# A change to a kernel

A Trainium2 kernel in raw Bass. Each change is traced through the code before it is run; then its result is given, and at the end why.

## The inputs

The reference program's inputs, by name, type and shape:

~~~text
x: float32 [6250, 256]
src: int32 [100000]
dst: int32 [100000]
L0_gnn_Wsrc: float32 [256, 256]
L0_gnn_bsrc: float32 [256]
L0_gnn_Wdst: float32 [256, 256]
L0_gnn_bdst: float32 [256]
L0_gnn_Wval: float32 [256, 256]
L0_gnn_bval: float32 [256]
L0_gnn_attn: float32 [1, 8, 32]
L0_mix_kln_weight: float32 [8, 1, 32]
L0_mix_kln_bias: float32 [8, 1, 32]
L0_mix_vln_weight: float32 [8, 1, 32]
L0_mix_vln_bias: float32 [8, 1, 32]
L0_ffn_Wr: float32 [256, 8]
L0_ffn_br: float32 [8]
L0_ffn_W1: float32 [8, 256, 512]
L0_ffn_b1: float32 [8, 512]
L0_ffn_W2: float32 [8, 512, 256]
L0_ffn_b2: float32 [8, 256]
L0_ffn_gamma: float32 [256]
L0_ffn_beta: float32 [256]
~~~

## The kernel

This version passes the check below. Parts that the changes do not touch are left out, as marked.

~~~python
import concourse.bass as bass
from concourse import mybir
from concourse.alu_op_type import AluOpType as ALU
from contextlib import ExitStack
FP32 = mybir.dt.float32
I32 = mybir.dt.int32
U32 = mybir.dt.uint32
I16 = mybir.dt.int16
ACT = mybir.ActivationFunctionType
AX = mybir.AxisListType
N_NODES, N_EDGES, D, HEADS, EXPERTS, FF = 6250, 100000, 256, 8, 8, 512
P = 128
HC = D // HEADS
NT = -(-N_NODES // P)
NP = NT * P
G = 7
NG = NT // G
CHUNKS = P // HEADS
BLOCKS = -(-N_EDGES // (CHUNKS * P))
ET = CHUNKS * BLOCKS
EP = ET * P
CE = BLOCKS * P
U = 16
H = 4
# ... lines 25 to 27 left out
MSG = D + HEADS
PAD_NODE = NP - 1
FAR = 1e37
LN_EPS, MIX_EPS = 1e-5, 1e-5
# ... lines 32 to 35 left out
C_IDENT, C_BLOCK, C_IOTA = 0, P, 2 * P
# ... lines 37 to 40 left out
C_END = C_ONE + 1
# ... lines 42 to 45 left out
class Steps:
    def __init__(self, eng, sem):
        self.eng, self.sem, self.base, self.k, self.i, self.n = eng, sem, 0, 0, None, 0
    def done(self, ins):
        ins.then_inc(self.sem, 1)
        self.k += 1
    def value(self):
        return self.base + self.k if self.i is None else self.i * self.n + (self.base + self.k)
    def link(self, ins):
        self.done(ins)
        self.eng.wait_ge(self.sem, self.value())
    def enter(self, i, n, first):
        self.base, self.k, self.i, self.n = self.base + self.k - first * n, 0, i, n
    def leave(self, last):
        assert self.k == self.n, (self.k, self.n)
        self.base, self.k, self.i = self.base + last * self.n, 0, None
def gps_layer(nc, a, out, dram):
    ctx = ExitStack()
    with ctx:
        def sb(stack, name, shape, dt=FP32):
            return stack.enter_context(nc.sbuf_tensor(name, shape, dt))
        def sem(name):
            return ctx.enter_context(nc.semaphore(name))
        r1 = sb(ctx, "r1", [P, NT * D + 2])
        r2 = sb(ctx, "r2", [P, NT * MSG])
        r3 = sb(ctx, "r3", [P, NT * D])
        const = sb(ctx, "const", [P, C_END])
        rows = sb(ctx, "rows", [P, 3 * D])
        bank01 = ctx.enter_context(nc.psum_tensor("bank01", [P, 2, 512], FP32))
        bank = [bank01[:, 0, :], bank01[:, 1, :]] + [
            ctx.enter_context(nc.psum_tensor(f"bank{i}", [P, 512], FP32)) for i in range(2, 8)]
        ident = const[:, C_IDENT:C_IDENT + P]
        tiles = lambda r: r[:, 0:NT * D].rearrange("p (t d) -> p t d", d=D)
        X, XT_ALL, FDST = tiles(r1), tiles(r2), tiles(r3)
        unsorted = sb(ctx, "unsorted", [1, 1], I32)
        node_phase(nc, ctx, sb, sem, a, dram, X, XT_ALL, FDST, r2, unsorted, const, rows, bank, ident)
        sort_phase(nc, ctx, sb, sem, a, dram, r1, r2, unsorted, const)
        scores = r1[:, 0:ET * HEADS]
        weights = r1[:, ET * HEADS:2 * ET * HEADS]
# ... lines 85 to 92 stand in the diff
        stats = sb(loc, "stats", [P, G, 6])
        aggr = sb(loc, "aggr", [P, G, 2])
        mv = sb(loc, "mv", [P, NT, 2])
        rs = sb(loc, "rs", [P, 4, NT])
        xn = sb(loc, "xn", [P, G, D])
# ... lines 98 to 101 left out
        small = sb(loc, "small", [P, 3, G * HEADS])
# ... lines 103 to 108 left out
        x_loaded, stats_done = sem("x_loaded"), sem("stats_done")
        x_in, w_in, ones_set = sem("x_in"), sem("w_in"), sem("ones_set")
        dve_a, dve_b = sem("dve_a"), sem("dve_b")
        rstd_sq = sem("rstd_sq")
        var_ready = sem("var_ready")
# ... lines 114 to 121 left out
        h_rows = dram["h"].rearrange("(t p) d -> p t d", p=P)
        base_rows = dram["base"].rearrange("(t p) d -> p t d", p=P)
        srow, scol = sem("srow"), sem("scol")
        mu = lambda t: mv[:, bass.ds(t, 1), 0:1].rearrange("p a b -> p (a b)")
        col = lambda k, t: rs[:, k, bass.ds(t, 1)]
# ... lines 127 to 130 left out
        with nc.Block() as block:
            @block.sync
            def _(sp):
                sp.dma_start(line[:, :], a["dst_line"]).then_inc(line_in, 16)
                sp.dma_start(wcat[:, :, :], a["wcat"]).then_inc(w_in, 16)
                sp.dma_start(const[:, :], a["const"]).then_inc(w_in, 16)
                sp.dma_start(rows[:, :], a["proj_bias"].partition_broadcast(P)).then_inc(w_in, 16)
                with sp.Fori(0, NG) as g:
                    sp.dma_start(X[:, bass.ds(g * G, G), :], x_rows[:, bass.ds(g * G, G), :]).then_inc(x_in, 16)
                    sp.wait_ge(x_in, g * 16 + 16)
                    sp.sem_inc(x_loaded, 1)
                for name in TABLES:
                    sp.dma_start(dram["t_" + name], a[name]).then_inc(tables_out, 16)
                sp.wait_ge(tables_out, 16 * len(TABLES))
            @block.gpsimd
            def _(pool):
                pool.memset(z[:, :, :, P:P + 1], 1.0).then_inc(ones_set, 1)
            @block.vector
            def _(dve):
# ... lines 150 to 154 left out
                with dve.Fori(0, NG) as g:
# ... lines 156 to 160 left out
                    dve.sem_inc(stats_done, 1)
# ... lines 162 to 167 left out
                dve.tensor_scalar(rs[:, 0, :], var, LN_EPS, None, ALU.add).then_inc(var_ready, 1)
# ... lines 169 to 172 left out
                dve.tensor_scalar(rs[:, 3, :], rs[:, 3, :], LN_EPS, None, ALU.add).then_inc(var_ready, 1)
# ... lines 174 to 178 left out
            def _(pe):
                pe.wait_ge(fall, 2)
                pe.wait_ge(w_in, 48)
                pe.matmul(bank[0][0:1, 0:1], most, const[0:LINES, C_ONE:C_ONE + 1], start=True, stop=True
                          ).then_inc(fall_sum, 1)
            @block.scalar
            def _(act):
                act.wait_ge(var_ready, 1)
                act.activation(rs[:, 2, :], rs[:, 0, :], ACT.Sqrt).then_inc(rstd_sq, 1)
                act.wait_ge(var_ready, 2)
                act.activation(rs[:, 2, :], rs[:, 3, :], ACT.Sqrt).then_inc(rstd_sq, 1)
# ... lines 190 to 192 left out
        with nc.Block() as block:
            @block.vector
            def _(dve):
                st = Steps(dve, dve_b)
                def evac(g, us):
                    for u in us:
# ... lines 199 to 203 left out
                        dve.scalar_tensor_tensor(pj[:, s, :], b[0][:, :], col(1, g * G + u), rows[:, 0:2 * D],
                                                 ALU.mult, ALU.add).then_inc(pj_ready, 1)
                        dve.scalar_tensor_tensor(FDST[:, bass.ds(g * G + u, 1), :].rearrange("p a d -> p (a d)"),
                                                 b[1][:, 0:D], col(1, g * G + u), rows[:, 2 * D:3 * D],
                                                 ALU.mult, ALU.add).then_inc(proj_done, 1)
                def group(g, before):
                    first = isinstance(g, int) and g == 0
# ... lines 211 to 213 left out
                    for u in range(G):
                        t = g * G + u
                        dve.tensor_scalar(xn[:, u, :], X[:, bass.ds(t, 1), :].rearrange("p a d -> p (a d)"),
                                          mu(t), col(0, t), ALU.subtract, ALU.mult).then_inc(xn_ready, 1)
# ... lines 218 to 223 left out
                    dve.scalar_tensor_tensor(heads(dz), bc(small[:, 0, :]), -1.0 / HC, heads(xn),
                                             ALU.mult, ALU.add).then_inc(dz_ready, 1)
                    before(range(4, 6))
                    dve.wait_ge(sq_ready, g + 1)
                    dve.tensor_reduce(small[:, 1, :], heads(sq), AX.X, ALU.add).then_inc(ss_ready, 1)
# ... lines 229 to 250 left out
            def _(act):
                def group(g):
                    first = isinstance(g, int) and g == 0
# ... lines 254 to 273 left out
            def _(pool):
                with pool.Fori(0, NG) as g:
                    pool.wait_ge(xt_ready, g * 4 + 4)
                    pool.tensor_copy(XT_ALL[:, bass.ds(g * G, G), :], xt[:, :, :]).then_inc(xt_kept, 1)
            @block.tensor
            def _(pe):
# ... lines 280 to 286 left out
                def group(g, before):
                    first = isinstance(g, int) and g == 0
# ... lines 289 to 339 left out
            def _(sp):
                sp.dma_start(kvw[:, :], a["mix_rows"].partition_broadcast(P)).then_inc(kvin, 16)
                sp.dma_start(kvc[:, :], a["mix_cols"]).then_inc(kvin, 16)
                with sp.Fori(0, NG) as g:
                    sp.wait_ge(base_ready, g * G + G)
                    sp.dma_start(base_rows[:, bass.ds(g * G, G), :], hst[:, :, :]).then_inc(base_stored, 16)
                sp.wait_ge(base_stored, NG * 16)
# ... lines 347 to 368 left out
                def group(g):
                    if not isinstance(g, int):
                        dve.wait_ge(base_stored, g * 16)
                    for u in range(G):
                        dve.wait_ge(mix_in_psum, g * G + (u + 1))
                        dve.tensor_tensor(hst[:, u, :], bank[2 + u % 4][:, 0:D],
                                          X[:, bass.ds(g * G + u, 1), :].rearrange("p a d -> p (a d)"),
                                          ALU.add).then_inc(base_ready, 1)
# ... lines 377 to 380 left out
            def _(act):
                act.activation(xt[:, :, :], XT_ALL[:, 0:G, :], ACT.Copy).then_inc(xt_again, 1)
                with act.Fori(1, NG) as g:
                    act.wait_ge(mix_in_psum, g * G)
                    act.activation(xt[:, :, :], XT_ALL[:, bass.ds(g * G, G), :], ACT.Copy).then_inc(xt_again, 1)
# ... lines 386 to 391 left out
                def group(g):
                    pe.wait_ge(xt_again, g + 1)
                    for u in range(G):
                        if not (isinstance(g, int) and u < 4):
                            pe.wait_ge(base_ready, g * G + reuse(u, 4))
                        for f in range(2):
                            last = pe.matmul(bank[2 + u % 4][:, f * P:(f + 1) * P], xt[:, u, f * P:(f + 1) * P],
                                             kv[:, f, :], start=True, stop=True)
                        last.then_inc(mix_in_psum, 1)
# ... lines 401 to 421 left out
def sort_phase(nc, ctx, sb, sem, a, dram, r1, r2, unsorted, const):
    with ExitStack() as loc:
        dst = sb(loc, "so_dst", [P, ET], I32)
        src = sb(loc, "so_src", [P, ET], I32)
# ... lines 426 to 527 left out
def score_phase(nc, ctx, sb, sem, a, dram, FDST, scores, r2, const, rows, bank, ident):
    with ExitStack() as loc:
        src = sb(loc, "src", [P, ET], I32)
# ... lines 531 to 553 left out
            def _(sp):
                sp.dma_start(src[:, :], dram["t_src_t"]).then_inc(in_s, 16)
                sp.dma_start(dline[:, :], dram["t_dst_line"][:, 1:1 + LW]).then_inc(in_s, 16)
                sp.dma_start(dlast[0:1, :], dram["t_dst_last"]).then_inc(in_s, 16)
                sp.dma_start(attn[:, 0:D], a["attn"].partition_broadcast(P)).then_inc(in_s, 16)
                sp.dma_start(attn[:, D:2 * D], a["attn"].partition_broadcast(P)).then_inc(in_s, 16)
                sp.wait_ge(d16, 1)
                sp.dma_start(d16_line, dline16[:, :]).then_inc(d16_out, 16)
                sp.wait_ge(d16_out, 16)
            @block.vector
            def _(dve):
                dve.wait_ge(in_s, 80)
                dve.tensor_copy(dline16[:, :], dline[:, :]).then_inc(d16, 1)
                dve.tensor_scalar(dlast[0:1, :], dlast[0:1, :], 7, None, ALU.arith_shift_right).then_inc(dl, 1)
        def dtile(eng, s):
            return eng.value_load(dlast[0:1, bass.ds(s, 1)], min_val=0, max_val=NT - 1)
        with nc.Block() as block:
            @block.gpsimd
            def _(pool):
                def rnd(i):
                    first = isinstance(i, int)
# ... lines 575 to 589 left out
            def _(sp):
                def rnd(i):
                    first = isinstance(i, int)
# ... lines 593 to 657 left out
            def _(pe):
# ... lines 659 to 661 left out
                def rnd(i):
                    first = isinstance(i, int)
                    for q in range(Q):
# ... lines 665 to 669 left out
                        def pair(d, start, k):
                            pe.wait_ge(oht_ready, d + (s + 1))
                            for u in us:
                                ins = pe.matmul(dest(u), oht[:, hf, k, (u % H) * P:(u % H + 1) * P],
# ... lines 674 to 703 left out
def softmax_phase(nc, ctx, sb, sem, dram, r2, r3, scores, r1, bank, ident, weights):
    with ExitStack() as loc:
# ... lines 706 to 711 left out
        sc = r3[:, 0:CE]
# ... lines 713 to 721 left out
            def _(sp):
                for h in range(HEADS):
                    sp.dma_start(dst_c[h * CHUNKS:(h + 1) * CHUNKS, :], dram["t_dst_chunks"]).then_inc(in_c, 16)
            @block.scalar
            def _(act):
                def group(g):
                    if not isinstance(g, int):
                        act.wait_ge(tin, g * 2)
                    for u in range(G):
                        act.activation(stage[:, u, :].rearrange("p (h j) -> p h j", h=HEADS),
                                       sc4[:, bass.ds(g * G + u, 1), :, :].rearrange("p a h j -> p (a h) j"),
                                       ACT.Copy).then_inc(staged, 1)
                group(0)
                with act.Fori(1, NG) as g:
                    group(g)
            @block.tensor
            def _(pe):
                def group(g):
                    for k in range(2):
                        if not isinstance(g, int):
                            pe.wait_ge(tout, g * 2 + (k - 1))
                        n = 4 - k
                        pe.wait_ge(staged, g * G + (4 * k + n))
                        for u in range(n):
                            last = pe.transpose(bank[k][:, u * P:(u + 1) * P], stage[:, 4 * k + u, :], ident)
                        last.then_inc(tin, 1)
# ... lines 748 to 796 left out
        with nc.Block() as block:
            @block.vector
            def _(dve):
                def group(g):
                    if not isinstance(g, int):
                        dve.wait_ge(wps, g * 2)
                    sl = bass.ds(g * G * P, G * P)
                    dve.tensor_tensor(stage[:, :, :].rearrange("p u q -> p (u q)"), sc[:, sl], top[:, sl],
                                      ALU.subtract).then_inc(sub, 1)
                    for k in range(2):
                        n = 4 - k
                        dve.wait_ge(wps, g * 2 + (k + 1))
                        for u in range(n):
                            ins = dve.tensor_copy(
                                w4[:, bass.ds(g * G + 4 * k + u, 1), :, :].rearrange("p a h j -> p (a h) j"),
                                bank[k][:, u * P:(u + 1) * P].rearrange("p (h j) -> p h j", h=HEADS))
                        ins.then_inc(wev, 1)
# ... lines 814 to 817 left out
            def _(act):
                def group(g):
                    act.wait_ge(sub, g + 1)
                    if not isinstance(g, int):
                        act.wait_ge(wps, g * 2)
                    act.activation(stage2[:, :, :], stage[:, :, :], ACT.Exp).then_inc(ex, 1)
                group(0)
                with act.Fori(1, NG) as g:
                    group(g)
            @block.tensor
            def _(pe):
                def group(g):
                    pe.wait_ge(ex, g + 1)
                    for k in range(2):
                        if not isinstance(g, int):
                            pe.wait_ge(wev, g * 2 + (k - 1))
                        for u in range(4 - k):
                            last = pe.transpose(bank[k][:, u * P:(u + 1) * P], stage2[:, 4 * k + u, :], ident)
                        last.then_inc(wps, 1)
                group(0)
                with pe.Fori(1, NG) as g:
                    group(g)
def message_phase(nc, ctx, sb, sem, a, dram, weights, r2, r3, const, bank01):
    with ExitStack() as loc:
# ... lines 842 to 848 left out
        acc = r2[:, :].rearrange("p (t m) -> p t m", m=MSG)
# ... lines 850 to 856 left out
        with nc.Block() as block:
            @block.sync
            def _(sp):
                sp.dma_start(dst[:, :], dram["t_dst_t"]).then_inc(in_m, 16)
                sp.dma_start(dlast[0:1, :], dram["t_dst_last"]).then_inc(in_m, 16)
            @block.vector
            def _(dve):
                dve.wait_ge(in_m, 32)
                dve.tensor_copy(dstf[:, :], dst[:, :])
                dve.memset(zero[:, :], 0.0)
                dve.memset(msg[:, :, :], 0.0)
                dve.tensor_scalar(dlast[0:1, :], dlast[0:1, :], 7, None, ALU.arith_shift_right).then_inc(dl2, 1)
        def dtile(eng, s):
            return eng.value_load(dlast[0:1, bass.ds(s, 1)], min_val=0, max_val=NT - 1)
        with nc.Block() as block:
            @block.sync
            def _(sp):
                def rnd(i):
                    for q in range(Q):
                        if not isinstance(i, int):
                            sp.wait_ge(msg_ready, i * Q + (q + 1 - Q))
                        sp.dma_start(fv[:, q * H:q * H + H, :],
                                     fv_rows[:, bass.ds(i * U + q * H, H), :]).then_inc(fv_in[q], 16)
                rnd(0)
                with sp.Fori(1, ROUNDS) as i:
                    rnd(i)
            @block.scalar
            def _(act):
                cur = act.alloc_register("cur_s2a")
                act.reg_mov(cur, 0)
                with act.Fori(0, ROUNDS) as i:
                    for q in range(Q):
# ... lines 889 to 891 left out
                        act.activation(msg[:, q % 2 * H:q % 2 * H + H, D:MSG],
                                       weights[:, bass.ds(s * H * HEADS, H * HEADS)].rearrange(
                                           "p (u h) -> p u h", h=HEADS), ACT.Copy).then_inc(wcol, 1)
                        def extra_pair(d):
                            act.wait_ge(oh_used, d + s)
                            act.activation(acc[:, bass.ds(d - 1, 1), :].rearrange("p a m -> p (a m)"),
                                           sums(d - 1), ACT.Copy).then_inc(flushed, 1)
                        pair_loop(act, cur, None, last, lambda d: None, extra_pair)
                act.wait_ge(oh_used, ET // H + NT - 1)
                act.activation(acc[:, NT - 1, :], sums(NT - 1), ACT.Copy).then_inc(flushed, 1)
            @block.vector
            def _(dve):
# ... lines 904 to 906 left out
                def rnd(i):
                    first = isinstance(i, int)
                    for q in range(Q):
# ... lines 910 to 913 left out
                        if q >= 2 or not first:
                            dve.wait_ge(oh_used, dve.snap(prev, min_val=0, max_val=NT - 1) + (s - 1))
                        wt = weights[:, bass.ds(s * H * HEADS, H * HEADS)].rearrange(
                            "p (u h) -> p u h", h=HEADS).unsqueeze(3).to_broadcast([P, H, HEADS, HC])
                        dve.tensor_tensor(msg[:, us, 0:D].rearrange("p u (h c) -> p u h c", c=HC),
                                          fv[:, q * H:q * H + H, :].rearrange("p u (h c) -> p u h c", c=HC), wt,
                                          ALU.mult).then_inc(msg_ready, 1)
# ... lines 921 to 935 left out
            def _(pe):
# ... lines 937 to 939 left out
                with pe.Fori(0, ROUNDS) as i:
                    for q in range(Q):
# ... lines 942 to 944 left out
                        def pair(d, start, k):
                            pe.wait_ge(oh_ready, d + (s + 1))
                            for u in range(H):
                                ins = pe.matmul(sums(d), oh[:, hf, k, u, :], msg[:, hf * H + u, :],
                                                start=start and u == 0, stop=True, skip_group_check=True)
                            ins.then_inc(oh_used, 1)
                        def extra_pair(d):
# ... lines 952 to 1007 stand in the diff
    with ExitStack() as loc:
        stats = sb(loc, "stats_f", [P, G, 6])
        aggr = sb(loc, "aggr_f", [P, G, 2])
        mv = sb(loc, "mv_f", [P, NT, 2])
        rs = sb(loc, "rs_f", [P, 2, NT])
        wr = sb(loc, "wr", [P, 2, EXPERTS])
        ones = sb(loc, "ones", [P, P])
        br = sb(loc, "br", [1, EXPERTS])
        w1 = sb(loc, "w1", [P, 2, 2, FF])
        w2 = sb(loc, "w2", [P, 2, FC, D])
        b1 = sb(loc, "b1", [P, 2, FC])
        b2 = sb(loc, "b2", [P, 2, D])
        b2c = sb(loc, "b2c", [P, D])
        gb = sb(loc, "gb", [P, 2, D])
        rt = sb(loc, "rt", [1, 12, 8])
        rti = sb(loc, "rti", [1, 8], U32)
        mrow = sb(loc, "mrow", [1, D])
# ... lines 1025 to 1031 stand in the diff
            with dve.Fori(0, NG) as g:
                st.enter(g, 2 * G + 1, 0)
                wait(g)
                for u in range(G):
                    ins = dve.bn_stats(stats[:, u, :], src[:, bass.ds(g * G + u, 1), :].rearrange("p a d -> p (a d)"))
                    st.done(ins) if u < G - 1 else st.link(ins)
                dve.sem_inc(stats_done, 1)
                for u in range(G):
                    ins = dve.bn_aggr(aggr[:, u, :], stats[:, u, :])
# ... lines 1041 to 1067 stand in the diff
        col = lambda k, t: rs[:, k, bass.ds(t, 1)]
        mu = lambda t: mv[:, bass.ds(t, 1), 0:1].rearrange("p a b -> p (a b)")
# ... lines 1070 to 1077 stand in the diff
                    for u in range(G):
# ... lines 1079 to 1087 stand in the diff
                dve.wait_ge(mc, 1)
                st.link(dve.tensor_copy(mcol[:, :], bank[7][:, 0:2]))
                dve.tensor_copy(mcol[:, :], mcol[:, :]).then_inc(mr, 1)
                dve.wait_ge(mc, 2)
                r = lambda k: rt[:, k, :]
                r1c = lambda k, c: rt[:, k, c:c + 1]
                st.link(dve.tensor_tensor(r(0), bank[5][0:1, 0:EXPERTS], br[:, :], ALU.add))
                def softmax(src, n, dst, k):
                    st.link(dve.tensor_reduce(r1c(k, 0), rt[:, src, 0:n], AX.X, ALU.max))
                    dve.tensor_scalar(rt[:, dst, 0:n], rt[:, src, 0:n], r1c(k, 0), None, ALU.subtract).then_inc(exs, 1)
                    count[0] += 1
                    dve.wait_ge(exd, count[0])
                    st.link(dve.tensor_reduce(r1c(k, 1), rt[:, dst, 0:n], AX.X, ALU.add))
                    st.link(dve.reciprocal(r1c(k, 2), r1c(k, 1)))
# ... lines 1102 to 1107 left out
                st.link(dve.tensor_tensor(r(4), r(3), r(1), ALU.mult))
# ... lines 1109 to 1115 left out
                dve.wait_ge(ex_in, 8 * 16)
                for e in range(2):
                    st.link(dve.tensor_scalar(w2[:, e, :, :], w2[:, e, :, :], wb[:, e:e + 1], None, ALU.mult))
                st.link(dve.tensor_scalar(b2c[:, :], b2[:, 0, :], wb[:, 0:1], None, ALU.mult))
                st.link(dve.scalar_tensor_tensor(b2c[:, :], b2[:, 1, :], wb[:, 1:2], b2c[:, :], ALU.mult, ALU.add))
# ... lines 1121 to 1130 stand in the diff
                        n = min(2, G - 2 * k)
                        pe.wait_ge(xs_ready, g * G + (2 * k + n))
                        if not (first and k < 2):
                            pe.wait_ge(t_ev, g * 4 + (k - 1))
                        for u in range(n):
                            for f in range(2):
                                last = pe.transpose(bank[k % 2][:, (2 * u + f) * P:(2 * u + f + 1) * P],
                                                    xs[:, 2 * k + u, f * P:(f + 1) * P], ident)
                        last.then_inc(t_ps, 1)
                    for u in range(G):
                        one = const[:, C_REAL:C_REAL + 1] if stop and u == G - 1 else ones[:, 0:1]
                        last = pe.matmul(bank[6][0:1, 0:D], one, xs[:, u, :],
# ... lines 1143 to 1149 left out
                for f in range(2):
                    last = pe.matmul(bank[7][:, f:f + 1], mrow[0:1, f * P:(f + 1) * P], ones[0:1, 0:1],
                                     start=True, stop=True)
                last.then_inc(mc, 1)
                pe.wait_ge(mr, 2)
                for f in range(2):
                    last = pe.matmul(bank[5][0:1, 0:EXPERTS], mcol[:, f:f + 1], wr[:, f, :], start=f == 0, stop=f == 1)
                last.then_inc(mc, 1)
                pe.wait_ge(wbp, 1)
# ... lines 1159 to 1175 stand in the diff
                    one = lambda v: v[bass.ds(x, 1)]
                    sp.dma_start(w1[:, e, :, :], one(a["w1"]).rearrange("a p k f -> p (a k) f")).then_inc(ex_in, 16)
                    sp.dma_start(w2[:, e, :, :], one(a["w2"]).rearrange("a p k f -> p (a k) f")).then_inc(ex_in, 16)
                    sp.dma_start(b1[:, e, :], one(a["b1"]).rearrange("a p k -> p (a k)")).then_inc(ex_in, 16)
                    sp.dma_start(b2[:, e, :], one(a["b2"]).rearrange("a d -> (a d)").partition_broadcast(P)
                                 ).then_inc(ex_in, 16)
                sp.wait_ge(ex_in, 8 * 16)
        up, act_done, y_ps, o_ready, x1b, dvf = sem("up"), sem("act_done"), sem("y_ps"), sem("o_ready"), sem("x1b"), sem("dvf")
        add_b = sem("add_b")
        Q = G * P // 2
        xft3 = r2[:, 0:NT * D].rearrange("p (t f q) -> p f t q", f=2, q=P)
        HT = 2 * FC * 4
        with nc.Block() as block:
            @block.tensor
            def _(pe):
                def group(g):
                    first = isinstance(g, int) and g == 0
                    n = 0
                    for e in range(2):
                        for c in range(FC):
                            for q in range(2):
                                t0, nt = (0, 4) if q == 0 else (4, 3)
                                if not (first and n < 4):
                                    pe.wait_ge(act_done, g * (4 * FC) + (n - 3))
# ... lines 1200 to 1206 left out
                    pe.wait_ge(act_done, g * (4 * FC) + 4 * FC)
                    for u in range(G):
                        if not (first and u < 4):
                            pe.wait_ge(o_ready, g * G + reuse(u, 4))
                        for m in range(2 * FC):
                            last = pe.matmul(bank[4 + u % 4][:, 0:D], gt[:, m, u * P:(u + 1) * P],
                                             w2[:, m // FC, m % FC, :], start=m == 0, stop=m == 2 * FC - 1)
                        last.then_inc(y_ps, 1)
                group(0)
                with pe.Fori(1, NG) as g:
                    group(g)
            @block.scalar
            def _(act):
                def group(g):
                    if not isinstance(g, int):
                        act.wait_ge(y_ps, g * G)
                    n = 0
                    for e in range(2):
                        for c in range(FC):
                            for q in range(2):
                                t0, nt = (0, 4) if q == 0 else (4, 3)
                                act.wait_ge(up, g * (4 * FC) + (n + 1))
                                act.activation(gt[:, e * FC + c, t0 * P:(t0 + nt) * P], bank[n % 4][:, 0:nt * P],
                                               ACT.Gelu, bias=b1[:, e, c:c + 1]).then_inc(act_done, 1)
                                n += 1
                group(0)
                with act.Fori(1, NG) as g:
                    group(g)
            @block.gpsimd
            def _(pool):
                with pool.Fori(0, NT) as t:
                    v = x1[:, bass.ds(t, 1), :].rearrange("p a d -> p (a d)")
                    pool.tensor_tensor(v, v, gb[:, 1, :], ALU.add).then_inc(x1b, 1)
            @block.vector
            def _(dve):
                with dve.Fori(0, NG) as g:
                    for u in range(G):
                        v = xf[:, bass.ds(g * G + u, 1), :].rearrange("p a d -> p (a d)")
                        dve.tensor_tensor(v, v, b2c[:, :], ALU.add).then_inc(add_b, 1)
                    for u in range(G):
                        v = xf[:, bass.ds(g * G + u, 1), :].rearrange("p a d -> p (a d)")
                        dve.wait_ge(add_b, g * G + (u + 1))
                        dve.wait_ge(y_ps, g * G + (u + 1))
                        dve.tensor_tensor(v, bank[4 + u % 4][:, 0:D], v, ALU.add).then_inc(o_ready, 1)
                st = Steps(dve, dvf)
                stats_pass(dve, st, xf, lambda g: dve.wait_ge(o_ready, NT))
                dve.tensor_scalar(rs[:, 0, :], mv[:, :, 1:2].rearrange("p t o -> p (t o)"), LN_EPS, None,
                                  ALU.add).then_inc(var_ready, 1)
        o1, out_ready, stored = sem("o1"), sem("out_ready"), sem("stored")
        o_rows = out.rearrange("(t p) d -> p t d", p=P)
        with nc.Block() as block:
            @block.scalar
            def _(act):
                act.activation(rs[:, 1, :], rs[:, 0, :], ACT.Sqrt).then_inc(sd, 1)
            @block.vector
            def _(dve):
                dve.wait_ge(sd, 2)
                dve.reciprocal(rs[:, 0, :], rs[:, 1, :]).then_inc(o1, 1)
                dve.wait_ge(o1, 1)
                def group(g):
                    if not isinstance(g, int):
                        dve.wait_ge(stored, g * 16)
                    for u in range(G):
                        t = g * G + u
                        dve.scalar_tensor_tensor(xs[:, u, :], xf[:, bass.ds(t, 1), :].rearrange("p a d -> p (a d)"),
                                                 mu(t), gb[:, 0, :], ALU.subtract, ALU.mult).then_inc(o1, 1)
                    for u in range(G):
                        t = g * G + u
                        dve.wait_ge(o1, g * G + (u + 2))
                        dve.scalar_tensor_tensor(xs[:, u, :], xs[:, u, :], col(0, t),
                                                 x1[:, bass.ds(t, 1), :].rearrange("p a d -> p (a d)"),
                                                 ALU.mult, ALU.add).then_inc(out_ready, 1)
                group(0)
                with dve.Fori(1, NG) as g:
                    group(g)
            @block.sync
            def _(sp):
                with sp.Fori(0, NG) as g:
                    sp.wait_ge(out_ready, g * G + G)
                    sp.dma_start(o_rows[:, bass.ds(g * G, G), :], xs[:, :, :]).then_inc(stored, 16)
                sp.wait_ge(stored, NG * 16)
DEBUG = False
def kernel(x, src, dst, L0_gnn_Wsrc, L0_gnn_bsrc, L0_gnn_Wdst, L0_gnn_bdst, L0_gnn_Wval, L0_gnn_bval, L0_gnn_attn,
           L0_mix_kln_weight, L0_mix_kln_bias, L0_mix_vln_weight, L0_mix_vln_bias, L0_ffn_Wr, L0_ffn_br, L0_ffn_W1,
           L0_ffn_b1, L0_ffn_W2, L0_ffn_b2, L0_ffn_gamma, L0_ffn_beta):
    import numpy as np
    import concourse.bacc as bacc
    from concourse.bass_utils import run_bass_kernel_spmd as run
# ... lines 1295 to 1298 left out
    src_p = np.concatenate([A(src), np.zeros(EP - N_EDGES, np.int32)])
    around = np.concatenate([np.int32([-1]), dst_p, np.int32([NP])])
    iota = np.arange(P, dtype=np.float32)
    const = np.zeros((P, C_END), np.float32)
# ... lines 1303 to 1342 left out
    dram = {name: nc.dram_tensor(f"s_{name}", shape, dt, kind=kind).ap() for name, shape, dt in (
# ... lines 1344 to 1351 left out
~~~

## The check

Each version is built for the chip and then run in the instruction-level simulator with its race detector on. The run must end, and the outputs must be finite and agree with the reference within bounds. A version can fail by a data race, a semaphore race, a deadlock, NaN or inf, wrong values, a read of memory that it has not written, or a refusal by the build. The simulator fills memory that was never written with NaN and refuses most reads of bytes that still belong to an earlier tile.

## Change 1, to the kernel above

~~~diff
--- before.py
+++ after.py
@@ -85,8 +85,7 @@
         score_phase(nc, ctx, sb, sem, a, dram, FDST, scores, r2, const, rows, bank, ident)
         softmax_phase(nc, ctx, sb, sem, dram, r2, r3, scores, r1, bank, ident, weights)
         message_phase(nc, ctx, sb, sem, a, dram, weights, r2, r3, const, bank01)
-        combine_phase(nc, ctx, sb, sem, dram, r2, tiles(r3))
-        ffn_phase(nc, ctx, sb, sem, a, out, tiles(r3), r1, r2, const, bank, ident)
+        ffn_phase(nc, ctx, sb, sem, a, dram, out, tiles(r3), r1, r2, const, bank, ident)
 def node_phase(nc, ctx, sb, sem, a, dram, X, XT_ALL, FDST, r2, unsorted, const, rows, bank, ident):
     with ExitStack() as loc:
         wcat = sb(loc, "wcat", [P, 2, 3 * D])
@@ -952,56 +951,7 @@
                             pe.wait_ge(flushed, d)
                             pair(d, True, 1)
                         pair_loop(pe, cur, None, last, lambda d: pair(d, False, 0), extra_pair)
-def combine_phase(nc, ctx, sb, sem, dram, r2, x1):
-    with ExitStack() as loc:
-        acc = r2[:, :].rearrange("p (t m) -> p t m", m=MSG)
-        base = sb(loc, "base_g", [P, G, D])
-        hh = sb(loc, "hh", [P, G, D])
-        den = sb(loc, "den", [P, G, HEADS])
-        rec = sb(loc, "rec", [P, G, HEADS])
-        pre = sb(loc, "pre", [P, G, D])
-        sl = sb(loc, "sl", [P, G, D])
-        in_b, in_h, dvc, pre_ready, sl_ready, x1_ready = (
-            sem("in_b"), sem("in_h"), sem("dvc"), sem("pre_ready"), sem("sl_ready"), sem("x1_ready"))
-        h_rows = dram["h"].rearrange("(t p) d -> p t d", p=P)
-        base_rows = dram["base"].rearrange("(t p) d -> p t d", p=P)
-        with nc.Block() as block:
-            @block.sync
-            def _(sp):
-                def group(g):
-                    if not isinstance(g, int):
-                        sp.wait_ge(x1_ready, g)
-                    sp.dma_start(base[:, :, :], base_rows[:, bass.ds(g * G, G), :]).then_inc(in_b, 16)
-                    sp.dma_start(hh[:, :, :], h_rows[:, bass.ds(g * G, G), :]).then_inc(in_h, 16)
-                group(0)
-                with sp.Fori(1, NG) as g:
-                    group(g)
-            @block.vector
-            def _(dve):
-                st = Steps(dve, dvc)
-                with dve.Fori(0, NG) as g:
-                    st.enter(g, 2 + G, 0)
-                    st.link(dve.tensor_scalar(den[:, :, :], acc[:, bass.ds(g * G, G), D:MSG], 1e-30, None, ALU.max))
-                    st.link(dve.reciprocal(rec[:, :, :], den[:, :, :]))
-                    for u in range(G):
-                        ins = dve.tensor_tensor(
-                            pre[:, u, :].rearrange("p (h c) -> p h c", c=HC),
-                            acc[:, bass.ds(g * G + u, 1), 0:D].rearrange("p a (h c) -> p (a h) c", c=HC),
-                            rec[:, u, :].unsqueeze(2).to_broadcast([P, HEADS, HC]), ALU.mult)
-                        st.done(ins) if u < G - 1 else st.link(ins)
-                    dve.wait_ge(in_h, g * 16 + 16)
-                    dve.tensor_tensor(pre[:, :, :], pre[:, :, :], hh[:, :, :], ALU.add).then_inc(pre_ready, 1)
-                    dve.wait_ge(sl_ready, g + 1)
-                    dve.wait_ge(in_b, g * 16 + 16)
-                    dve.tensor_tensor(x1[:, bass.ds(g * G, G), :], base[:, :, :], sl[:, :, :], ALU.add
-                                      ).then_inc(x1_ready, 1)
-                    st.leave(NG)
-            @block.scalar
-            def _(act):
-                with act.Fori(0, NG) as g:
-                    act.wait_ge(pre_ready, g + 1)
-                    act.activation(sl[:, :, :], pre[:, :, :], ACT.Silu).then_inc(sl_ready, 1)
-def ffn_phase(nc, ctx, sb, sem, a, out, x1, r1, r2, const, bank, ident):
+def ffn_phase(nc, ctx, sb, sem, a, dram, out, x1, r1, r2, const, bank, ident):
     xf = r1[:, 0:NT * D].rearrange("p (t d) -> p t d", d=D)
     xft = r2[:, 0:NT * D].rearrange("p (t f q) -> p f t q", f=2, q=P)
     FC = FF // P
@@ -1025,7 +975,14 @@
         mcol = sb(loc, "mcol", [P, 2])
         wb = sb(loc, "wb", [P, 2])
         gt = sb(loc, "gt", [P, 2 * FC, G * P])
-        xs = gt[:, 0:2, :].rearrange("p a b -> p (a b)").rearrange("p (u d) -> p u d", d=D)
+        slot = lambda k: gt[:, 2 * k:2 * k + 2, :].rearrange("p a b -> p (a b)").rearrange("p (u d) -> p u d", d=D)
+        xs, base, hh, pre = slot(0), slot(1), slot(2), slot(3)
+        sl = w1[:, :, :, :].rearrange("p e k f -> p (e k f)")[:, 0:G * D].rearrange("p (u d) -> p u d", d=D)
+        den = sb(loc, "den", [P, G, HEADS])
+        rec = sb(loc, "rec", [P, G, HEADS])
+        acc = r2[:, :].rearrange("p (t m) -> p t m", m=MSG)
+        h_rows = dram["h"].rearrange("(t p) d -> p t d", p=P)
+        base_rows = dram["base"].rearrange("(t p) d -> p t d", p=P)
         stats_done = sem("stats_done_f")
         w_in, dva, dvb, var_ready, sd = sem("w_in_f"), sem("dva"), sem("dvb"), sem("var_f"), sem("sd_f")
         def stats_pass(dve, st, src, wait):
@@ -1041,27 +998,8 @@
                     st.done(ins) if u < G - 1 else st.link(ins)
                 st.link(dve.tensor_copy(mv[:, bass.ds(g * G, G), :], aggr[:, :, :]))
                 st.leave(NG)
-        with nc.Block() as block:
-            @block.sync
-            def _(sp):
-                sp.dma_start(wr[:, :, :], a["wr"]).then_inc(w_in, 16)
-                sp.dma_start(br[:, :], a["br"]).then_inc(w_in, 16)
-                sp.dma_start(gb[:, 0, :], a["gamma"].partition_broadcast(P)).then_inc(w_in, 16)
-                sp.dma_start(gb[:, 1, :], a["beta"].partition_broadcast(P)).then_inc(w_in, 16)
-                sp.wait_ge(w_in, 64)
-            @block.vector
-            def _(dve):
-                st = Steps(dve, dva)
-                dve.memset(ones[:, :], 1.0)
-                stats_pass(dve, st, x1, lambda g: None)
-                dve.tensor_scalar(rs[:, 0, :], mv[:, :, 1:2].rearrange("p t o -> p (t o)"), LN_EPS, None,
-                                  ALU.add).then_inc(var_ready, 1)
-                dve.wait_ge(sd, 1)
-                st.link(dve.reciprocal(rs[:, 0, :], rs[:, 1, :]))
-            @block.scalar
-            def _(act):
-                act.wait_ge(var_ready, 1)
-                act.activation(rs[:, 1, :], rs[:, 0, :], ACT.Sqrt).then_inc(sd, 1)
+        in_b, in_h, dvc, pre_ready, sl_ready, x1_ready, ones_set = (
+            sem("in_b"), sem("in_h"), sem("dvc"), sem("pre_ready"), sem("sl_ready"), sem("x1_ready"), sem("ones_set_f"))
         xs_ready, t_ps, t_ev, kept, sum_done = sem("xs_ready"), sem("t_ps"), sem("t_ev"), sem("kept"), sem("sum_done")
         mr, mc, lg, exs, exd, wbd, wbp = sem("mr"), sem("mc"), sem("lg"), sem("exs"), sem("exd"), sem("wbd"), sem("wbp")
         idx_ready, ex_in, w2_ready = sem("idx_ready"), sem("ex_in"), sem("w2_ready")
@@ -1070,8 +1008,40 @@
         with nc.Block() as block:
             @block.vector
             def _(dve):
-                def group(g):
-                    if not isinstance(g, int):
+                dve.memset(ones[:, :], 1.0).then_inc(ones_set, 1)
+                sa, sc = Steps(dve, dvc), Steps(dve, dva)
+                def combine(g):
+                    first = isinstance(g, int) and g == 0
+                    sa.enter(g, 3, 0)
+                    sa.link(dve.tensor_scalar(den[:, :, :], acc[:, bass.ds(g * G, G), D:MSG], 1e-30, None, ALU.max))
+                    sa.link(dve.reciprocal(rec[:, :, :], den[:, :, :]))
+                    if not first:
+                        dve.wait_ge(sl_ready, g)
+                    sa.link(dve.tensor_tensor(
+                        pre[:, :, :].rearrange("p t (h c) -> p t h c", c=HC),
+                        acc[:, bass.ds(g * G, G), 0:D].rearrange("p t (h c) -> p t h c", c=HC),
+                        rec[:, :, :].unsqueeze(3).to_broadcast([P, G, HEADS, HC]), ALU.mult))
+                    dve.wait_ge(in_h, g * 16 + 16)
+                    dve.tensor_tensor(pre[:, :, :], pre[:, :, :], hh[:, :, :], ALU.add).then_inc(pre_ready, 1)
+                    sa.leave(0)
+                    sa.base = 0
+                def norm(g):
+                    first = isinstance(g, int) and g == 0
+                    sc.enter(g, 2 * G + 2, 0)
+                    dve.wait_ge(x1_ready, g + 1)
+                    for u in range(G):
+                        ins = dve.bn_stats(stats[:, u, :], x1[:, bass.ds(g * G + u, 1), :].rearrange("p a d -> p (a d)"))
+                        sc.done(ins) if u < G - 1 else sc.link(ins)
+                    dve.sem_inc(stats_done, 1)
+                    for u in range(G):
+                        ins = dve.bn_aggr(aggr[:, u, :], stats[:, u, :])
+                        sc.done(ins) if u < G - 1 else sc.link(ins)
+                    sc.link(dve.tensor_copy(mv[:, bass.ds(g * G, G), :], aggr[:, :, :]))
+                    dve.tensor_scalar(rs[:, 0, bass.ds(g * G, G)], aggr[:, :, 1:2].rearrange("p t o -> p (t o)"),
+                                      LN_EPS, None, ALU.add).then_inc(var_ready, 1)
+                    dve.wait_ge(sd, g + 1)
+                    sc.link(dve.reciprocal(rs[:, 0, bass.ds(g * G, G)], rs[:, 1, bass.ds(g * G, G)]))
+                    if not first:
                         dve.wait_ge(t_ps, g * 4)
                         dve.wait_ge(kept, g)
                         dve.wait_ge(sum_done, g)
@@ -1079,9 +1049,15 @@
                         t = g * G + u
                         dve.tensor_scalar(xs[:, u, :], x1[:, bass.ds(t, 1), :].rearrange("p a d -> p (a d)"),
                                           mu(t), col(0, t), ALU.subtract, ALU.mult).then_inc(xs_ready, 1)
-                group(0)
-                with dve.Fori(1, NG) as g:
-                    group(g)
+                    sc.leave(0)
+                    sc.base = 0
+                combine(0)
+                combine(1)
+                norm(0)
+                with dve.Fori(2, NG) as g:
+                    combine(g)
+                    norm(g - 1)
+                norm(NG - 1)
                 st = Steps(dve, dvb)
                 dve.wait_ge(sum_done, NG)
                 dve.tensor_scalar(mrow[:, :], bank[6][0:1, 0:D], 1.0 / N_NODES, None, ALU.mult).then_inc(mr, 1)
@@ -1121,10 +1097,14 @@
             @block.gpsimd
             def _(pool):
                 with pool.Fori(0, NG) as g:
-                    pool.wait_ge(xs_ready, g * G + G)
-                    pool.tensor_copy(xf[:, bass.ds(g * G, G), :], xs[:, :, :]).then_inc(kept, 1)
+                    pool.wait_ge(sl_ready, g + 1)
+                    pool.wait_ge(in_b, g * 16 + 16)
+                    pool.tensor_tensor(x1[:, bass.ds(g * G, G), :], base[:, :, :], sl[:, :, :], ALU.add
+                                       ).then_inc(x1_ready, 1)
             @block.tensor
             def _(pe):
+                pe.wait_ge(ones_set, 1)
+                pe.wait_ge(w_in, 64)
                 def group(g, start, stop):
                     first = isinstance(g, int) and start
                     for k in range(4):
@@ -1159,17 +1139,44 @@
                 pe.matmul(bank[4][:, 0:2], ones[0:1, :], rt[:, 10, 0:2], start=True, stop=True).then_inc(wbd, 1)
             @block.scalar
             def _(act):
-                with act.Fori(0, NG) as g:
+                def silu(g):
+                    if not isinstance(g, int):
+                        act.wait_ge(x1_ready, g)
+                    act.wait_ge(pre_ready, g + 1)
+                    act.activation(sl[:, :, :], pre[:, :, :], ACT.Silu).then_inc(sl_ready, 1)
+                def norm(g):
+                    act.wait_ge(var_ready, g + 1)
+                    act.activation(rs[:, 1, bass.ds(g * G, G)], rs[:, 0, bass.ds(g * G, G)], ACT.Sqrt).then_inc(sd, 1)
                     for k in range(4):
                         n = min(2, G - 2 * k)
                         act.wait_ge(t_ps, g * 4 + (k + 1))
                         act.activation(r2[:, bass.ds((g * G + 2 * k) * D, n * D)], bank[k % 2][:, 0:n * D],
                                        ACT.Copy).then_inc(t_ev, 1)
+                    act.activation(xf[:, bass.ds(g * G, G), :], xs[:, :, :], ACT.Copy).then_inc(kept, 1)
+                silu(0)
+                with act.Fori(1, NG) as g:
+                    silu(g)
+                    norm(g - 1)
+                norm(NG - 1)
                 for c, (dst, n) in enumerate(((1, EXPERTS), (5, EXPERTS), (8, 2))):
                     act.wait_ge(exs, c + 1)
                     act.activation(rt[:, dst, 0:n], rt[:, dst, 0:n], ACT.Exp).then_inc(exd, 1)
             @block.sync
             def _(sp):
+                def rows_in(g):
+                    if not isinstance(g, int):
+                        sp.wait_ge(pre_ready, g)
+                    sp.dma_start(hh[:, :, :], h_rows[:, bass.ds(g * G, G), :]).then_inc(in_h, 16)
+                    if not isinstance(g, int):
+                        sp.wait_ge(x1_ready, g)
+                    sp.dma_start(base[:, :, :], base_rows[:, bass.ds(g * G, G), :]).then_inc(in_b, 16)
+                rows_in(0)
+                sp.dma_start(wr[:, :, :], a["wr"]).then_inc(w_in, 16)
+                sp.dma_start(br[:, :], a["br"]).then_inc(w_in, 16)
+                sp.dma_start(gb[:, 0, :], a["gamma"].partition_broadcast(P)).then_inc(w_in, 16)
+                sp.dma_start(gb[:, 1, :], a["beta"].partition_broadcast(P)).then_inc(w_in, 16)
+                with sp.Fori(1, NG) as g:
+                    rows_in(g)
                 sp.wait_ge(idx_ready, 1)
                 for e in range(2):
                     x = sp.value_load(rti[0:1, e:e + 1], min_val=0, max_val=EXPERTS - 1)
~~~

### Trace

1. Inventory, in diff order.
 - Call site: `combine_phase` goes and `ffn_phase` gains `dram`.
 - `combine_phase` is deleted, with its own block.
 - Buffers: `gt` is cut into four slots (`xs`, `base`, `hh`, `pre`), `sl` lies over `w1`, `den` and `rec` are new, and `acc` views r2.
 - The first ffn block is deleted: loads, `stats_pass` on x1, Sqrt, reciprocal. New semaphores include `ones_set`.
 - DVE: `combine(g)` and `norm(g)` on `dvc` and `dva`, one group apart.
 - Pool: the copy to xf becomes the add that writes x1. PE: two waits are added.
 - ACT: Silu, per-group Sqrt, evacuation to r2 and the xf copy. SP: rows_in and the four w_in loads.

2. Shapes. NT=49, G=7, NG=7, D=256, MSG=264. Each `gt` slot is 2*896 = 1792 = G*D floats, and slots 0..3 use rows 0..7 of 8. `sl` takes 1792 of the 2048 floats of `w1`. All slots are disjoint.

3. Space. Bytes per partition: r1 50184, r2 51744, r3 50176, rows 3072, unsorted 4, sum 155180. Then stats 168, aggr 56, mv 392, rs 392, wr 64, ones 512, br 32 give 156796. w1 8192, w2 8192, b1 32, b2 2048, b2c 1024, gb 2048 give 178332. rt 384, rti 32, mrow 1024, mcol 8, wb 8, gt 28672 give 208460. `const` is at least 385 columns, 1540 bytes, so 210000; den and rec add 448, making 210448. About 208 KiB is 212992. The exact C_END is left out, so this stays open, with about 2.5 KB to spare.

4. Step counts. `combine` links three times with n=3: group 0 waits 1..3, group 1 waits 4..6, group 6 ends at 21. `norm` has 7 + 7 + 1 + 1 = 16 = 2*G+2, so `leave` asserts true; `norm(g - 1)` at g=2 waits from 16 on. The two streams use separate semaphores, so their interleaving does not mix counts.

5. Can the start deadlock? DVE runs combine(0) on in_h 16, giving pre_ready 1. ACT silu(0) gives sl_ready 1; Pool has in_b 16 and gives x1_ready 1. combine(1) waits sl_ready 1 and in_h 32; SP issued that load after pre_ready 1. ACT silu(1) waits x1_ready 1 and pre_ready 2, both reached. norm(0) waits x1_ready 1, gives var_ready 1; ACT norm(0) gives sd 1. Middle trip g=3: combine(3) waits sl_ready 3, from silu(2), whose needs are x1_ready 2 and pre_ready 3; norm(2) then waits t_ps 8, kept 2, sum_done 2, all from ACT and PE work on group 1. Last: norm(6) waits t_ps 24, kept 6, sum_done 6. No cycle appears.

6. Does ACT overwrite acc in r2 before DVE reads it? ACT norm(g-1) writes columns below g*1792. It follows silu(g), whose `act.wait_ge(pre_ready, g + 1)` means combine(g) is finished. combine(g+1) reads from (g+1)*1848. For g=1: writes below 1792, concurrent reads from 3696. At g=6 the writes stop at 10752, and norm(6) writes to 12544 after every combine. Disjoint or ordered.

7. Slot reuse. `pre` is rewritten after sl_ready g; `hh` reloads after pre_ready g; `base` after x1_ready g; `sl` is rewritten after x1_ready g; `xs` after t_ps, kept and sum_done. Each in-flight DMA on in_h and in_b is waited out before the next is issued. The `w1` load over `sl` follows `idx_ready`; the inc is left out, though DVE has by then passed x1_ready 7 in norm(6).

8. Removed waits. The old block's `sp.wait_ge(w_in, 64)` and block end covered wr, br and ones. PE now waits ones_set 1 and w_in 64; DVE reads br after mc 2, which PE gives after that wait; gb is first read in a later block. The old DVE wait on sd 1 is replaced by `dve.wait_ge(sd, g + 1)`, with Sqrt of the same group before it.

9. Operand legality. Pool's add reads base and sl and writes x1, all SBUF; the Trainium skill's page on the PSUM buffer bars GpSimd from PSUM only. The four-dimension product matches the form in message_phase.

10. Remaining readers of renumbered semaphores: is any absolute count stale? `sd` and `var_ready` are also used later. The last ffn block, untouched, has ACT `act.activation(rs[:, 1, :], rs[:, 0, :], ACT.Sqrt).then_inc(sd, 1)` and DVE `dve.wait_ge(sd, 2)`, then `dve.reciprocal(rs[:, 0, :], rs[:, 1, :]).then_inc(o1, 1)`. Before, sd stood at 1 on entry, so 2 meant this Sqrt. Now norm runs for groups 0..6 and sd stands at 7 on entry; this Sqrt raises it to 8. `wait_ge(sd, 2)` is met at once.

11. Does anything else order the pair? Both are the first instructions of their engines in one block. DVE's next wait, `dve.wait_ge(o1, 1)`, is on its own reciprocal. So DVE reads rs[:, 1, :] while ACT writes it, and writes rs[:, 0, :] while ACT reads it. The Trainium skill's architecture overview says engines run in parallel and synchronize only through semaphores. rs[:, 1, :] holds old square roots from norm, so a stale read would be finite and wrong as well.

12. `var_ready` stands at 7 and becomes 8 with no wait printed afterwards, so it does no harm. `stats_done` has no printed wait.

13. Weighing. The fused pipeline holds in the printed lines. The unordered ACT and DVE accesses to `rs` in the last block occur on every schedule, since sd is at least 7 on entry. The race detector should report a data race there before the output comparison could show wrong values. Space is the only other, weak, doubt.

Verdict before the run: it fails with a data race (chance of passing: 4 in 100).

### Result

The version failed with a data race.

~~~text
RaceCondition: Single-core race (core 0)
READ(rs_f) without proper synchronization with prior op WRITE(rs_f) which is DVE instruction #2174, but this READ is only synchronized with DVE instructions through #2173.
Prior Instruction I-6616 : DVE Reciprocal wait:S[sd_f]>=2 out=[dt.float32@rs_f_set:[[98, 128], [1, 49]]] in=[dt.float32@rs_f_set+49:[[98, 128], [1, 49]]]  update:S[o1]++1
Current Instruction I-6612 : ACT Activation out=[dt.float32@rs_f_set+49:[[98, 128], [1, 49]]] in=[dt.float32@rs_f_set:[[98, 128], [1, 49]], 0, 1, 0] func=ActivationFunctionType.Sqrt  update:S[sd_f]++1
~~~

## Trying a fix

Steps 10 and 11 found this: I-6616 is the DVE reciprocal released by `S[sd_f]>=2`, and I-6612 is the ACT Sqrt whose increment makes sd 8. The wait must count that Sqrt after the NG increments of `norm`, so it needs NG + 1.

~~~diff
--- before.py
+++ after.py
@@ -1268,5 +1268,5 @@
             @block.vector
             def _(dve):
-                dve.wait_ge(sd, 2)
+                dve.wait_ge(sd, NG + 1)
                 dve.reciprocal(rs[:, 0, :], rs[:, 1, :]).then_inc(o1, 1)
                 dve.wait_ge(o1, 1)
~~~

With NG = 7 the reciprocal waits for 8, which only the last Sqrt can supply, and that Sqrt waits on nothing in its block, so no deadlock arises. Both the read of `rs[:, 1, :]` and the write of `rs[:, 0, :]` then follow it. No space changes. The run had already reached the last block, so the fused pipeline had passed the race checks made up to there; the output comparison remains the main risk. Chance of passing: 93 in 100.

The patched version passed the check.

The pass confirms that 8 is reached and that no later race or wrong value was hidden behind the report; the patched version was not run on a chip. The patch cures the fault: the reciprocal needs that Sqrt's output, so no extra order is added and the fused pipeline stays whole. A separate semaphore for the last Sqrt, waited at 1, would be another place to mend.

## Why change 1 failed

A threshold on a semaphore that is never reset must count every earlier increment as well as the one it waits for. The rule comes from the code's own arithmetic. Before the change the removed block raised `sd` once, so the old threshold could be met by the last block's Sqrt alone, and that wait was the pair's protection.

A chip could be harmed too (not run): engines synchronize only through semaphores, so the reciprocal can take the old roots, and the Sqrt can read the reciprocal's output.

The trace in hindsight. Steps 10 and 11 decided the case, and both hold. The reported pair is the one on `rs[:, 0, :]`, one of the two overlaps that step 11 names.

One side remark in step 4 is false: "`norm(g - 1)` at g=2 waits from 16 on". The count starts at 16, but seven `bn_stats` increments precede the first link's wait, so the first wait on `dva` there is for 23.

The space total in step 3 rested on left-out constants. That doubt is settled, since the version was built and simulated. The no-cycle finding of step 5 is borne out by the patched version, which ran to its end.

To carry over. When a change alters how many times a semaphore is raised, as here from once to once per group, recount every later absolute wait on that semaphore, including waits in blocks that the diff does not touch.
